# A change to a kernel

A Trainium2 kernel in raw Bass. Each change is traced through the code before it is run; then its result is given, and at the end why.

## The inputs

From the reference program:

~~~python
kernel_name = 'mk_decoder_preln_d1_seqx_r8_e365d6'
~~~

The reference program's inputs, by name, type and shape:

~~~text
x: float32 [8, 128, 512]
ctx_4096: float32 [8, 128, 512]
L0_attn_Wq: float32 [512, 512]
L0_attn_Wk: float32 [128, 512]
L0_attn_Wv: float32 [128, 512]
L0_attn_Wo: float32 [512, 512]
L0_xattn_Wq: float32 [512, 4096]
L0_xattn_Wk: float32 [512, 512]
L0_xattn_Wv: float32 [512, 512]
L0_xattn_Wo: float32 [4096, 512]
L0_ffn_gate_w: float32 [512, 8]
L0_ffn_up_w: float32 [512, 1024]
L0_ffn_down_w: float32 [1024, 512]
L0_ffn_fc1_w: float32 [512, 256]
L0_ffn_fc2_w: float32 [256, 512]
L0_ffn_expert_w: float32 [256, 256]
L0_ffn_ln_gamma: float32 [512]
L0_ffn_ln_beta: float32 [512]
~~~

## The kernel

This version passes the check below. Parts that the changes do not touch are left out, as marked.

~~~python
from contextlib import ExitStack
import numpy as np
import concourse.bass as bass
from concourse import mybir
F32 = mybir.dt.float32
F32R = mybir.dt.float32r
ALU = mybir.AluOpType
ACT = mybir.ActivationFunctionType
AX = mybir.AxisListType
P = 128
NB = 8
D = 512
KC = D // P
EPS = 1e-5
SH, SKV, SD = 32, 8, 16
SG = SH // SKV
S_SCALE = 1.0 / float(np.sqrt(SD))
MASKED = -float(2.0 ** 126)
XH, XKV, XD = 32, 4, 128
XG = XH // XKV
# ... lines 21 to 27 left out
def decoder_layer(nc, x, ctx, s_wq, s_wk, s_wv, s_wo, x_wq, x_wk, x_wv, x_wo, gate_w, up_w, down_w,
                  fc1_w, fc2_w, expert_w, gamma, beta, rope, out):
    with ExitStack() as stack:
# ... lines 31 to 33 left out
        for region, size in (("X", 16 * KB), ("XT", 32 * KB), ("WQ", 32 * KB), ("WO", 32 * KB),
# ... lines 35 to 38 left out
        def sb(name, region, kb, shape, dt=F32):
            return nc.alloc_sbuf_tensor_at(name, [P, *shape], dt, offset=at[region] + int(kb * KB))
# ... lines 41 to 45 left out
        rope_t = sb("rope_t", "C", 1, [4 * SD])
# ... lines 47 to 51 left out
        bd_mask = sb("bd_mask", "C", 1.53125, [SG])
        bd_half = sb("bd_half", "C", 1.9375, [2, SG])
# ... lines 54 to 59 left out
        XTh = sb("XTh", "XT", 0, [KC, NB * P], F32R)
        XTl = sb("XTl", "XT", 16, [KC, NB * P], F32R)
        SQh = sb("SQh", "WO", 0, [KC, D], F32R)
        SQl = sb("SQl", "WO", 8, [KC, D], F32R)
        SOh = sb("SOh", "WO", 16, [SG, D], F32R)
        SOl = sb("SOl", "WO", 24, [SG, D], F32R)
# ... lines 66 to 69 left out
        SKVh = sb("SKVh", "KV", 0, [KC, 2 * P], F32R)
        SKVl = sb("SKVl", "KV", 4, [KC, 2 * P], F32R)
# ... lines 72 to 94 left out
        VBW = P + SD
        Vbdh = sb("Vbdh", "F", 0, [SKV * VBW], F32R)
        Vbdl = sb("Vbdl", "F", 4.5, [SKV * VBW], F32R)
        OTh, OTl = PTah[:, 0, :], PTal[:, 0, :]
        rope_q1 = sb("rope_q1", "WQ", 12, [KC, P])
        rope_q2 = sb("rope_q2", "WQ", 14, [KC, P])
        q_rot = sb("q_rot", "WQ", 28, [KC, P])
        rope_k1 = sb("rope_k1", "WQ", 30, [P])
# ... lines 103 to 109 stand in the diff
        WQh = sb("WQh", "WQ", 0, [XG, KC, P], F32R)
        WQl = sb("WQl", "WQ", 16, [XG, KC, P], F32R)
        WOh = sb("WOh", "WO", 0, [XG, D], F32R)
        WOl = sb("WOl", "WO", 16, [XG, D], F32R)
        Qh = sb("Qh", "Q", 0, [2, XG, KEYS], F32R)
        Ql = sb("Ql", "Q", 16, [2, XG, KEYS], F32R)
        Oh = sb("Oh", "O", 0, [2, XG, P], F32R)
        Ol = sb("Ol", "O", 8, [2, XG, P], F32R)
        KV = sb("KV", "KV", 0, [3, 1024], F32R)
# ... lines 119 to 129 left out
        DNh = sb("DNh", "XT", 0, [IC, D], F32R)
        DNl = sb("DNl", "XT", 16, [IC, D], F32R)
# ... lines 132 to 159 left out
        kv_scratch = nc.dram_tensor("kv_scratch", (XKV, NB, P, 1024), F32, kind="Internal").ap()
        bank = [stack.enter_context(nc.psum_tensor(f"bank{i}", [P, 512], F32)) for i in range(8)]
        def split3(pe, dst, lh, ll, rh, rl, start, stop):
            pe.matmul(dst, lh, rh, start=start, stop=False)
            pe.matmul(dst, lh, rl, start=False, stop=False)
            return pe.matmul(dst, ll, rh, start=False, stop=stop)
        ld_x0, ld_x, ld_q, ld_kv, ld_o, ld_xk, ld_xv, ld_rope = (sem(n) for n in (
            "ld_x0", "ld_x", "ld_q", "ld_kv", "ld_o", "ld_xk", "ld_xv", "ld_rope"))
        ld_cx = [sem(f"ld_cx{i}") for i in range(4)]
        st_u = [sem(f"st_u{i}") for i in range(SLOTS)]
        g_const, g_rstd1, g_rstd, g_kbd, g_norm, g_xk, g_xv = (sem(n) for n in (
            "g_const", "g_rstd1", "g_rstd", "g_kbd", "g_norm", "g_xk", "g_xv"))
        pe_w, pe_xn, pe_ct, pe_ht, pe_qkv, pe_u, pe_qk, pe_s, pe_pt, pe_pv, pe_wo = (sem(n) for n in (
            "pe_w", "pe_xn", "pe_ct", "pe_ht", "pe_qkv", "pe_u", "pe_qk", "pe_s", "pe_pt", "pe_pv", "pe_wo"))
        a_w, a_xn, a_ct, a_ht, a_v, a_u, a_qk, a_exp, a_pt, a_o = (sem(n) for n in (
            "a_w", "a_xn", "a_ct", "a_ht", "a_v", "a_u", "a_qk", "a_exp", "a_pt", "a_o"))
        a_wog, a_xk, a_xv = sem("a_wog"), sem("a_xk"), sem("a_xv")
        v_ptl_half, v_ol_half = sem("v_ptl_half"), sem("v_ol_half")
        v_c, v_w, v_st, v_xn, v_xnl, v_ctl, v_htl, v_rt, v_qr, v_vl, v_ul, v_qkl, v_kbd, v_nb, \
            v_rec, v_ptl, v_ol, v_x2, v_st2, v_xn2 = (sem(n) for n in (
                "v_c", "v_w", "v_st", "v_xn", "v_xnl", "v_ctl", "v_htl", "v_rt", "v_qr", "v_vl", "v_ul",
# ... lines 181 to 226 left out
        def raw_view(slot, dst):
            v = raw[:, slot, :]
            if len(dst.shape) == 3:
                v = v.rearrange("p (k n) -> p k n", k=dst.shape[1])
            return v
        def targets(kind, i):
            if kind == "wo":
                return WOh[:, i, :], WOl[:, i, :]
# ... lines 235 to 255 stand in the diff
            return 1 + max(n for n, (kind, i, _, part, _) in enumerate(UNITS)
                           if part == 0 and i == (b if kind == "v" else b // 4))
        block = stack.enter_context(nc.Block())
# ... lines 259 to 268 stand in the diff
            sp.dma_start(rawO[:], s_wo.rearrange("(m p) n -> p m n", p=P)).then_inc(ld_o, 16)
            sp.dma_start(rawXV[:], x_wv.rearrange("(k p) n -> p k n", p=P)).then_inc(ld_xv, 16)
            sp.dma_start(x_res[:, 1:, :], x[1:].rearrange("b t d -> t b d")).then_inc(ld_x, 16)
            for b in range(4, NB):
                sp.wait_ge(pe_ct, b - 3)
                sp.dma_start(cx[:, b - 4, :], ctx[b]).then_inc(ld_cx[b - 4], 16)
            def store_unit(n):
                kind, i, g, part, _ = UNITS[n]
                slot = n % SLOTS
                sp.wait_ge(v_ul, n + 1)
                for hl in range(2):
                    src = f32(KVst[:, slot, hl, :])
                    if kind == "k":
                        at_k = hl * KEYS + part * P
                        sp.dma_start(kv_scratch[g, 4 * i:4 * i + 4, :, at_k:at_k + P].rearrange("b p n -> p b n"),
                                     src.rearrange("p (b n) -> p b n", n=P)).then_inc(st_u[slot], 16)
                    else:
                        at_v = (2 + hl) * KEYS + part * P
                        sp.dma_start(kv_scratch[:, i, :, at_v:at_v + P].rearrange("g p n -> p g n"),
                                     src.rearrange("p (g n) -> p g n", n=P)).then_inc(st_u[slot], 16)
            def stored(count):
                for slot in range(SLOTS):
                    sp.wait_ge(st_u[slot], stored_in(slot, count))
            for n in range(U_L0 - 3):
                store_unit(n)
# ... lines 294 to 309 stand in the diff
                store_unit(n)
            def first_loads(g):
                for n in range(4):
                    src = wo_src(g, n)
                    sp.wait_ge(b_g_w, W0 + WPG * g + n - 3)
                    sp.dma_start(raw[:, n, :], src).then_inc(b_ld[n], 16)
            first_loads(0)
            for n in range(U_E0 + 2, NU):
                store_unit(n)
            stored(NU)
            def group(g, last):
# ... lines 321 to 324 left out
                for k in range(DUOS):
                    for n, (step, kind, i) in enumerate(w_loads):
                        if step == k and n >= 4:
                            sp.wait_ge(b_g_w, W0 + WPG * g + n - 3)
                            dst = targets(kind, i)[0]
                            src = (wo_src(g, i) if kind == "wo" else wq_src(g + 1, i) if kind == "wq"
                                   else ffn_chunks[i][0])
                            sp.dma_start(raw_view(n % 4, dst), src).then_inc(b_ld[n % 4], 16)
                    if k == 26 and not last:
                        first_loads(g + 1)
                    for done, gg, b in kv_loads:
                        if done == k + 1:
                            sp.wait_ge(b_pe_pv, DUOS * g + done)
                            sp.dma_start(f32(KV[:, b % 3, :]), kv_scratch[gg, b]).then_inc(b_kv[b % 3], 16)
            for g in range(XKV):
                group(g, g == XKV - 1)
            sp.wait_ge(b_pe_wo, PB * NB * XKV + 1)
            sp.dma_start(gam[:], gamma.partition_broadcast(P)).then_inc(c_ld, 16)
            sp.dma_start(bet[:], beta.partition_broadcast(P)).then_inc(c_ld, 16)
            sp.sem_inc(c_out[0], 16)
            sp.sem_inc(c_out[1], 16)
            with sp.Fori(0, NB // 2) as c:
                for t in range(2):
                    tile = sp.snap(2 * c + t)
                    sp.wait_ge(c_v_n, 6 * c + 3 * t + 9)
                    sp.dma_start(out[tile], yo[:, t, :]).then_inc(c_out[t], 16)
            sp.wait_ge(c_out[0], 16 * (NB // 2) + 16)
            sp.wait_ge(c_out[1], 16 * (NB // 2) + 16)
        @block.gpsimd
        def _(gp):
# ... lines 355 to 368 left out
            gp.affine_select(out=bd_half[:], in_=bd_half[:], compare_op=ALU.is_ge, fill=0.0, base=0,
                             pattern=[[-64, 2], [-SD, SG]], channel_multiplier=1).then_inc(g_const, 1)
            gp.wait_ge(g_const, 7)
            gp.affine_select(out=bd_half[:], in_=bd_half[:], compare_op=ALU.is_ge, fill=0.0, base=SD - 1,
                             pattern=[[64, 2], [SD, SG]], channel_multiplier=-1).then_inc(g_const, 1)
            gp.wait_ge(g_const, 8)
            gp.tensor_tensor(bd_mask[:], bd_half[:, 0, :], bd_half[:, 1, :], ALU.add).then_inc(g_const, 1)
            def diagonal_keys(b, ms):
                for m in ms:
                    gp.wait_ge(a_qk, 2 * b + 2)
                    src = f32(KTh[:, m, :]).unsqueeze(1).to_broadcast([P, SG, P])
                    gp.tensor_tensor(Kbdh[:, m, :].rearrange("p (c k) -> p c k", c=SG), src,
                                     bd_mask[:].unsqueeze(2).to_broadcast([P, SG, P]), ALU.mult).then_inc(g_kbd, 1)
            def lo_part(src, count, dst, hi):
                gp.wait_ge(b_a_w, count)
                gp.tensor_tensor(dst, src, f32(hi), ALU.subtract).then_inc(b_g_w, 1)
            def first_wq_lo(h):
                lo_part(raw_first[:, h, :].rearrange("p (k n) -> p k n", k=KC), h + 1, WQl[:, h, :, :], WQh[:, h, :, :])
            def normalise(b, j):
                gp.wait_ge(v_rec, SKV * b + j + 1)
                pj = Pa[:, j % PS, :].rearrange("p (c k) -> p c k", c=SG)
                gp.tensor_tensor(pj, pj, a_rec[:, SG * j:SG * j + SG].unsqueeze(2).to_broadcast([P, SG, P]),
                                 ALU.mult).then_inc(g_norm, 1)
            def batch(b, last):
                for j in range(2, SKV):
# ... lines 394 to 407 left out
            for kc in range(KC):
                gp.wait_ge(a_xk, kc + 1)
                gp.tensor_tensor(XKl[:, kc, :], rawXK[:, kc, :], f32(XKh[:, kc, :]), ALU.subtract).then_inc(g_xk, 1)
            gp.wait_ge(g_const, 9)
            diagonal_keys(0, range(KC))
            for kc in range(KC):
                gp.wait_ge(a_xv, kc + 1)
                gp.tensor_tensor(XVl[:, kc, :], rawXV[:, kc, :], f32(XVh[:, kc, :]), ALU.subtract).then_inc(g_xv, 1)
# ... lines 416 to 432 left out
            def group(g, last):
                chunks = chunk_steps(last)
                def split_weights(k):
                    for n, (step, kind, i) in enumerate(chunks):
                        if step == k:
                            hi, lo = targets(kind, i)
                            lo_part(raw_view(n % 4, lo), W0 + WPG * g + n + 1, lo, hi)
                for k in range(DUOS):
                    if k + 2 < DUOS:
                        norm(g, k + 2)
                    elif not last:
# ... lines 444 to 446 left out
                    split_weights(k)
                split_weights(DUOS)
            for g in range(XKV):
                group(g, g == XKV - 1)
# ... lines 451 to 453 left out
                    gp.wait_ge(c_v_n, 6 * c + 6)
                    gp.tensor_tensor(xb[:, t, :], x_res[:, 2 * c + t, :], bet[:], ALU.add).then_inc(c_g_xb, 1)
                for t in range(2 if last else 4):
                    inv_std(4 * c + t + 3)
            with gp.Fori(0, NB // 2 - 1) as c:
                pair(c, False)
            pair(NB // 2 - 1, True)
        @block.tensor
# ... lines 462 to 474 stand in the diff
                pe.wait_ge(v_xn, b + 1)
                for kc in range(KC):
                    op = pe.transpose(bank[0][:, kc * P:(kc + 1) * P], xn[:, kc * P:(kc + 1) * P], ident[:])
                op.then_inc(pe_xn, 1)
            def q_product(kcs):
                for kc in kcs:
                    op = split3(pe, bank[1][:], xnTh[:, kc, :], xnTl[:, kc, :], SQh[:, kc, :], SQl[:, kc, :],
                                kc == 0, kc == KC - 1)
                if KC - 1 in kcs:
                    op.then_inc(pe_qkv, 1)
            def kv_product(kcs):
                for kc in kcs:
                    op = split3(pe, bank[0][:, 0:2 * P], xnTh[:, kc, :], xnTl[:, kc, :], SKVh[:, kc, :],
                                SKVl[:, kc, :], kc == 0, kc == KC - 1)
                if KC - 1 in kcs:
                    op.then_inc(pe_qkv, 1)
            def turn_qk(b):
                pe.wait_ge(v_qr, 2 * b + 2)
                for m in range(KC):
                    op = pe.transpose(bank[1][:, m * P:(m + 1) * P], q_rot[:, m, :], ident[:])
                op.then_inc(pe_qk, 1)
                for m in range(KC):
                    op = pe.transpose(bank[4][:, m * P:(m + 1) * P], kr[:, m * P:(m + 1) * P], ident[:])
                op.then_inc(pe_qk, 1)
            def turn_context(b):
                pe.wait_ge(ld_cx[b % 4], 16 * (b // 4) + 16)
                for kc in range(KC):
                    op = pe.transpose(bank[CBANK[b]][:, kc * P:(kc + 1) * P], cx[:, b % 4, kc * P:(kc + 1) * P], ident[:])
                op.then_inc(pe_ct, 1)
            def turn_latents(b):
                pe.wait_ge(v_xn2, b + 1)
# ... lines 506 to 517 stand in the diff
                                    XTh[:, kc, cols], XTl[:, kc, cols], kc == 0, kc == KC - 1)
                    else:
# ... lines 520 to 526 stand in the diff
                    pe.wait_ge(a_exp, SKV * b + 2 * m - 1)
                for bk, _ in halves:
                    pe.matmul(bk[:].rearrange("p (c k) -> p c k", c=SG), ident_r[:],
                              mask_r[:].unsqueeze(1).to_broadcast([P, SG, P]), start=True, stop=False)
                pe.wait_ge(g_kbd, KC * b + m + 1)
                for bk, rows in halves:
                    pe.matmul(bk[:], QTh[rows, m, :], Kbdh[rows, m, :], start=False, stop=False)
                pe.wait_ge(v_qkl, 2 * b + 1)
                for bk, rows in halves:
                    pe.matmul(bk[:], QTl[rows, m, :], Kbdh[rows, m, :], start=False, stop=False)
                pe.wait_ge(v_kbd, KC * b + m + 1)
                for bk, rows in halves:
                    pe.matmul(bk[:], QTh[rows, m, :], Kbdl[rows, m, :], start=False, stop=True).then_inc(pe_s, 1)
# ... lines 540 to 544 left out
                                XTh[:, kc, pair * KEYS:(pair + 1) * KEYS], XTl[:, kc, pair * KEYS:(pair + 1) * KEYS],
                                kc == 0, kc == KC - 1)
                op.then_inc(b_pe_q, 1)
            def first_queries(heads):
                for h in heads:
                    queries(h + 1, h, 0, QBANK[h // 2])
            def batch(b, last):
                def turn(j):
# ... lines 553 to 559 stand in the diff
                                          Pa[:, j % PS, c * P:(c + 1) * P], ident[:])
                    op.then_inc(pe_pt, 1)
                def values(j):
                    if j == SKV - 1:
                        for n, split in enumerate((v_ptl_half, v_ptl)):
                            pe.wait_ge(split, SKV * b + SKV if n else b + 1)
                            cols = slice(n * KEYS, (n + 1) * KEYS)
# ... lines 567 to 570 left out
                    pe.wait_ge(v_ptl, SKV * b + j + 1)
                    if j == 0:
                        pe.wait_ge(v_vl, b + 1)
                        pe.wait_ge(v_ul, U_B0 + 2 * b)
                    op = split3(pe, bank[7][:], Vbdh[:, j * P:(j + 1) * P], Vbdl[:, j * P:(j + 1) * P],
                                PTah[:, j % 2, :], PTal[:, j % 2, :], j == 0, False)
                for j in range(SKV):
# ... lines 578 to 584 stand in the diff
                            if b:
                                pe.wait_ge(v_htl, b)
                            else:
                                pe.wait_ge(v_ctl, 6)
                            turn_xn(b + 1)
                        scores(b, 2)
                    if j == 2 and not last:
                        pe.wait_ge(v_xnl, b + 2)
                        pe.wait_ge(v_ul, U_B0 + 2 * b + 1)
                        q_product((0, 1))
                    if j == 3:
                        scores(b, 3)
                        if not last:
                            q_product((2, 3))
                    if j == 4 and not last:
                        kv_product(range(KC))
# ... lines 601 to 607 stand in the diff
                        values(j - 1)
                values(SKV - 1)
                if not last:
# ... lines 611 to 617 stand in the diff
                    op = split3(pe, bank[6][:], OTh[:, g * P:(g + 1) * P], OTl[:, g * P:(g + 1) * P], SOh[:, g, :],
                                SOl[:, g, :], g == 0, g == SG - 1)
                op.then_inc(pe_wo, 1)
                if not last:
                    scores(b + 1, 1)
                unit(U_E0 - 1 if last else U_B0 + 2 * b + 1)
                if not last:
# ... lines 625 to 676 stand in the diff
                b, i = k // PB, k % PB
                slot = b % 3
                if i == 0:
                    pe.wait_ge(b_kv[slot], 16 * ((3 if slot < 2 else 2) * g + b // 3 + 1))
                if b % 2 == 0:
                    pe.wait_ge(b_v_q, 4 + 16 * g + 4 * (b // 2) - 4 + i + 1)
                for h in range(2):
# ... lines 684 to 709 left out
            unit(U_E0)
            unit(U_E0 + 1)
            pe.wait_ge(v_x2, NB)
            unit(U_E0 + 2)
            unit(U_E0 + 3)
            unit(U_E0 + 4)
# ... lines 716 to 718 left out
            pe.wait_ge(v_ul, U_E0 + 1)
# ... lines 720 to 730 left out
            def group(g, last):
                for k in range(DUOS):
                    if k + 2 < DUOS or not last:
                        if k + 2 < DUOS:
                            if k:
                                pe.wait_ge(b_a_exp, DUOS * g + k)
                            elif g:
# ... lines 738 to 751 left out
                    if k < DUOS - XG or not last:
                        if k % 2 == 0:
                            pe.wait_ge(b_v_q, 4 + 16 * g + k // 2)
                        if g == 0 and k == 0:
                            pe.wait_ge(v_ul, NU)
# ... lines 757 to 768 left out
            for g in range(XKV):
                group(g, g == XKV - 1)
            pe.wait_ge(b_g_w, W0 + WPG * (XKV - 1) + XG + NUP + NFC)
            pe.wait_ge(c_v_g0, 3)
            def pair(c, last):
# ... lines 774 to 785 left out
                for n in range(IC // 2):
# ... lines 787 to 799 left out
                    if n == 1:
                        pe.wait_ge(b_g_w, W0 + WPG * (XKV - 1) + XG + NUP + NFC + 1)
# ... lines 802 to 818 left out
                pe.wait_ge(b_g_w, W0 + WPG * (XKV - 1) + XG + NF)
                pe.wait_ge(b_v_x, NB * XKV + 1)
# ... lines 821 to 826 left out
                    op.then_inc(c_pe_y, 1)
            with pe.Fori(0, NB // 2 - 1) as c:
                pair(c, False)
            pair(NB // 2 - 1, True)
        @block.scalar
        def _(act):
            def hi(dst, src):
# ... lines 834 to 843 stand in the diff
            def xn_hi(b):
                act.wait_ge(pe_xn, b + 1)
                hi(xnTh[:], bank[0][:].rearrange("p (k n) -> p k n", k=KC)).then_inc(a_xn, 1)
            def values_hi(b):
                act.wait_ge(pe_qkv, 2 * b + 2)
                hi(Vbdh[:].rearrange("p (j c) -> p j c", c=VBW)[:, :, 0:SD],
                   bank[0][:, P:2 * P].rearrange("p (j d) -> p j d", j=SKV)).then_inc(a_v, 1)
            def qk_hi(b):
                act.wait_ge(pe_qk, 2 * b + 1)
                hi(QTh[:], bank[1][:].rearrange("p (k n) -> p k n", k=KC)).then_inc(a_qk, 1)
                act.wait_ge(pe_qk, 2 * b + 2)
                hi(KTh[:], bank[4][:].rearrange("p (k n) -> p k n", k=KC)).then_inc(a_qk, 1)
            def context_hi(b):
                act.wait_ge(pe_ct, b + 1)
                hi(XTh[:, :, b * P:(b + 1) * P],
                   bank[CBANK[b]][:].rearrange("p (k n) -> p k n", k=KC)).then_inc(a_ct, 1)
            def latents_hi(b):
                act.wait_ge(pe_ht, b + 1)
                act.wait_ge(pe_u, ctx_units(b))
                hi(XTh[:, :, b * P:(b + 1) * P], bank[0][:].rearrange("p (k n) -> p k n", k=KC)).then_inc(a_ht, 1)
            def unit_hi(n):
                act.wait_ge(pe_u, n + 1)
                if n >= SLOTS:
                    act.wait_ge(st_u[n % SLOTS], 32 * (n // SLOTS))
                hi(KVst[:, n % SLOTS, 0, :], bank[UNITS[n][4]][:]).then_inc(a_u, 1)
            def probs(b, j):
                act.wait_ge(v_nb, SKV * b + j + 1)
                if SKV * b + j >= PS:
                    act.wait_ge(pe_pt, SKV * b + j - PS + 1)
                for c in range(SG):
                    h = SG * j + c
                    op = act.activation(Pa[:, j % PS, c * P:(c + 1) * P], bank[2 + j % 3][:, c * P:(c + 1) * P],
                                        ACT.Exp, bias=a_nb[:, h:h + 1], scale=1.0, accum_out=a_sum[:, h:h + 1])
                op.then_inc(a_exp, 1)
            def first_wq(h):
                act.wait_ge(b_ld_first, 16 * XG)
                act.wait_ge(pe_s, SKV * NB)
                hi(WQh[:, h, :, :], raw_first[:, h, :].rearrange("p (k n) -> p k n", k=KC)).then_inc(b_a_w, 1)
            def batch(b, last):
                for j in range(SKV):
                    act.wait_ge(pe_pt, SKV * b + j + 1)
                    hi(PTah[:, j % 2, :], bank[5 + j % 2][:]).then_inc(a_pt, 1)
                    if j + 3 < SKV:
                        probs(b, j + 3)
                    if j == 0:
                        unit_hi(U_B0 + 2 * b)
                        if not last:
                            xn_hi(b + 1)
                    if j in LAST_STEPS and last:
                        unit_hi(LAST_STEPS[j])
                if not last:
                    qk_hi(b + 1)
                act.wait_ge(pe_pv, b + 1)
                hi(OTh, bank[7][:]).then_inc(a_o, 1)
                if not last:
                    values_hi(b + 1)
                    for j in range(3):
                        probs(b + 1, j)
# ... lines 902 to 914 stand in the diff
            act.wait_ge(ld_xk, 16)
# ... lines 916 to 946 stand in the diff
                act.wait_ge(b_ld[slot], 16 * loads)
                hi(hi_dst, raw_view(slot, hi_dst)).then_inc(b_a_w, 1)
            def probs_b(g, k):
                act.wait_ge(b_v_nb, DUOS * g + k + 1)
                for h in range(2):
                    op = act.activation(Pb[:, k % 4, h, :], bank[k % 3][:, h * KEYS:(h + 1) * KEYS], ACT.Exp,
                                        bias=b_nb[:, k % 4, h:h + 1], scale=X_SCALE,
# ... lines 954 to 959 left out
            for n in range(4):
                first_wq(4 + n)
                unit_hi(U_E0 + n)
            unit_hi(U_E0 + 4)
            act.wait_ge(pe_u, NU)
# ... lines 965 to 982 left out
            def group(g, last):
                chunks = chunk_steps(last)
                def split_weights(k):
                    for n, (step, kind, i) in enumerate(chunks):
                        if step == k:
                            if kind == "wo":
                                act.wait_ge(b_pe_wo, PB * NB * g + 1)
                            elif kind == "wq" or i < NUP:
                                act.wait_ge(b_pe_q, XG + DUOS * g + 17 + i)
                            elif i < NUP + NFC:
                                act.wait_ge(b_pe_s, DUOS * g + 24)
                            elif i == NUP + NFC:
                                act.wait_ge(b_pe_pv, DUOS * g + 24)
                            else:
                                act.wait_ge(b_pe_q, XG + DUOS * g + 24)
                            weight(n % 4, 4 * g + n // 4 + 1, targets(kind, i)[0])
                for k in range(DUOS):
                    act.wait_ge(b_pe_pt, DUOS * g + k + 1)
                    hi(PTh[:, k % 2, :], bank[3 + k % 2][:]).then_inc(b_a_pt, 1)
                    if k + 2 < DUOS:
# ... lines 1003 to 1011 stand in the diff
                split_weights(DUOS)
            for g in range(XKV):
                group(g, g == XKV - 1)
            def x3_hi(c):
                for t in range(2):
                    act.wait_ge(c_pe_x, 2 * c + t + 1)
                    hi(X3h[:, :, t * P:(t + 1) * P],
# ... lines 1019 to 1039 left out
        def _(dve):
            def lo(dst, src, hi_part):
                return dve.tensor_tensor(dst, src, f32(hi_part), ALU.subtract)
            dve.memset(f32(Vbdh[:]), 0.0).then_inc(v_c, 1)
            dve.memset(f32(Vbdl[:]), 0.0).then_inc(v_c, 1)
            dve.wait_ge(g_const, 6)
            dve.tensor_copy(ident_r[:], ident[:]).then_inc(v_c, 1)
            dve.tensor_copy(mask_r[:], mask_f[:]).then_inc(v_c, 1)
            def ln1_stats(b):
                dve.drain()
                dve.bn_stats(stats1[:], x_res[:, b, :])
                dve.drain()
                dve.bn_aggr(mv1[:], stats1[:])
                dve.drain()
# ... lines 1054 to 1064 stand in the diff
            def norm_stats(src, sem_st):
                dve.drain()
                dve.bn_stats(stats[:], src)
                dve.drain()
                dve.bn_aggr(mv[:], stats[:])
                dve.drain()
                dve.tensor_scalar(var_eps[:], mv[:, 1:2], EPS, None, ALU.add).then_inc(sem_st, 1)
            HD = SD // 2
# ... lines 1073 to 1081 left out
            def rotate(src, t1, t2, m, nh, table):
                cosf, sinf = rope_t[:, table:table + SD], rope_t[:, table + SD:table + 2 * SD]
                s4, a4, b4 = (t.rearrange("p (m h d) -> p m h d", m=m, d=SD) if len(t.shape) == 2 else
                              t.rearrange("p m (h d) -> p m h d", d=SD) for t in (src, t1, t2))
# ... lines 1086 to 1096 left out
            def rope_k_parts(b):
                dve.wait_ge(pe_qkv, 2 * b + 2)
                rotate(bank[0][:, 0:P], rope_k1[:], rope_k2[:], 1, SKV, 0)
            def rope_k_sum(b):
                dve.wait_ge(v_rt, 6 * b + 6)
                k1, k2 = (t[:].rearrange("p (j d) -> p j d", d=SD).unsqueeze(2).to_broadcast([P, SKV, SG, SD])
                          for t in (rope_k1, rope_k2))
                dve.tensor_tensor(kr[:].rearrange("p (j g d) -> p j g d", j=SKV, g=SG), k1, k2,
                                  ALU.add).then_inc(v_qr, 1)
            def values_lo(b):
                dve.wait_ge(a_v, b + 1)
                vv = [t[:].rearrange("p (j c) -> p j c", c=VBW)[:, :, 0:SD] for t in (Vbdl, Vbdh)]
                lo(vv[0], bank[0][:, P:2 * P].rearrange("p (j d) -> p j d", j=SKV), vv[1]).then_inc(v_vl, 1)
# ... lines 1110 to 1114 left out
            def diagonal_keys(b, ms):
                dve.wait_ge(v_qkl, 2 * b + 2)
                for m in ms:
                    dve.tensor_tensor(Kbdl[:, m, :].rearrange("p (c k) -> p c k", c=SG),
                                      f32(KTl[:, m, :]).unsqueeze(1).to_broadcast([P, SG, P]),
                                      bd_mask[:].unsqueeze(2).to_broadcast([P, SG, P]), ALU.mult).then_inc(v_kbd, 1)
            def context_lo(b):
                dve.wait_ge(a_ct, b + 1)
                cols = slice(b * P, (b + 1) * P)
                lo(XTl[:, :, cols], bank[CBANK[b]][:].rearrange("p (k n) -> p k n", k=KC),
                   XTh[:, :, cols]).then_inc(v_ctl, 1)
# ... lines 1126 to 1130 left out
            def unit_lo(n):
                dve.wait_ge(a_u, n + 1)
                lo(KVst[:, n % SLOTS, 1, :], bank[UNITS[n][4]][:], KVst[:, n % SLOTS, 0, :]).then_inc(v_ul, 1)
            def maxima(b, j):
                dve.wait_ge(pe_s, SKV * b + j + 1)
                hs = slice(SG * j, SG * j + SG)
                dve.tensor_reduce(a_nb[:, hs], bank[2 + j % 3][:].rearrange("p (c k) -> p c k", c=SG), AX.X,
                                  ALU.max, negate=True).then_inc(v_nb, 1)
            def reciprocals_a(b, j):
                dve.wait_ge(a_exp, SKV * b + j + 1)
                hs = slice(SG * j, SG * j + SG)
                dve.reciprocal(a_rec[:, hs], a_sum[:, hs]).then_inc(v_rec, 1)
            def batch(b, last):
                for j in range(SKV):
# ... lines 1145 to 1148 left out
                    dve.wait_ge(a_pt, SKV * b + j + 1)
                    if j < SKV - 1:
# ... lines 1151 to 1155 left out
                    if j < 4:
                        reciprocals_a(b, j + 2)
                    if j == 0:
                        unit_lo(U_B0 + 2 * b)
                    if last:
                        if j in LAST_STEPS:
                            unit_lo(LAST_STEPS[j])
                        if j in (3, 4):
                            reciprocals_a(b, j + 3)
# ... lines 1165 to 1171 left out
                    if j == 3:
                        rope_q(b + 1)
                        reciprocals_a(b, 6)
                    if j == 4:
                        rope_k_parts(b + 1)
                        reciprocals_a(b, 7)
# ... lines 1178 to 1182 left out
                dve.wait_ge(a_o, b + 1)
                for n, done in enumerate((v_ol_half, v_ol)):
                    cols = slice(n * KEYS, (n + 1) * KEYS)
                    lo(OTl[:, cols], bank[7][:, cols], OTh[:, cols]).then_inc(done, 1)
                if not last:
                    maxima(b + 1, 0)
                    diagonal_keys(b + 1, (1,))
                    maxima(b + 1, 1)
# ... lines 1191 to 1197 stand in the diff
                if not last:
                    reciprocals_a(b + 1, 1)
                    maxima(b + 1, 2)
                dve.wait_ge(g_rstd, b + 1)
                dve.tensor_scalar(xn2[:], x_res[:, b, :], mv[:, 0:1], rstd[:], ALU.subtract,
                                  ALU.mult).then_inc(v_xn2, 1)
                if not last:
                    diagonal_keys(b + 1, (2, 3))
                unit_lo(U_E0 - 1 if last else U_B0 + 2 * b + 1)
                latents_lo(b)
# ... lines 1208 to 1217 stand in the diff
            dve.wait_ge(ld_rope, 16)
# ... lines 1219 to 1238 stand in the diff
            unit_lo(3)
            dve.wait_ge(ld_x, 16)
            ln1_stats(1)
# ... lines 1242 to 1248 stand in the diff
                dve.wait_ge(b_pe_s, DUOS * g + k + 1)
                dve.tensor_reduce(b_max[:, k % 4, :], bank[k % 3][:].rearrange("p (h k) -> p h k", h=2), AX.X,
                                  ALU.max).then_inc(b_v_mx, 1)
                dve.wait_ge(b_v_mx, DUOS * g + k + 1)
                dve.tensor_scalar(b_nb[:, k % 4, :], b_max[:, k % 4, :], -X_SCALE, None, ALU.mult).then_inc(b_v_nb, 1)
            def reciprocals(g, k):
                dve.wait_ge(b_a_exp, DUOS * g + k + 1)
                dve.reciprocal(b_rec[:, k % 4, :], b_sum[:, k % 4, :]).then_inc(b_v_rec, 1)
# ... lines 1257 to 1278 left out
            for n in range(U_E0, NU):
                unit_lo(n)
# ... lines 1281 to 1323 left out
            for g in range(XKV):
                group(g, g == XKV - 1)
# ... lines 1326 to 1410 left out
~~~

## The check

Each version is built for the chip and then run in the instruction-level simulator with its race detector on. The run must end, and the outputs must be finite and agree with the reference within bounds. A version can fail by a data race, a semaphore race, a deadlock, NaN or inf, wrong values, a read of memory that it has not written, or a refusal by the build. The simulator fills memory that was never written with NaN and refuses most reads of bytes that still belong to an earlier tile.

## Change 1, to the kernel above

~~~diff
--- before.py
+++ after.py
@@ -103,7 +103,7 @@
         rope_k2 = sb("rope_k2", "WQ", 30.5, [P])
         rawQ = sb("rawQ", "O", 0, [KC, D])
         rawO = sb("rawO", "O", 8, [KC, D])
-        rawOg = sb("rawOg", "P", 0, [KC, D])
+        rawOg = sb("rawOg", "XT", 0, [KC, NB * P])
         rawKV = sb("rawKV", "P", 0, [2, D])
         rawXK = sb("rawXK", "Q", 8, [KC, D])
         rawXV = sb("rawXV", "Q", 24, [KC, D])
@@ -235,21 +235,21 @@
             if kind == "wq":
                 return WQh[:, i, :, :], WQl[:, i, :, :]
             return ffn_chunks[i][1:]
-        WBANK = (2, 3, 4, 5, 6, 7, 5, 0, 5, 0)
-        CBANK = (2, 3, 4, 5, 1, 0, 6, 1)
+        WBANK = (6, 7, 2, 3, 4, 5, 5, 0, 5, 1)
+        CBANK = (6, 7, 2, 3, 5, 0, 1, 6)
         QBANK = (2, 3, 5, 4)
         LN3_STEPS = (14, 16)
-        U_START = [("k", 0, g, 0, 6 + g % 2) for g in range(XKV)] + [("v", 0, None, 0, 7)]
+        U_START = [("k", 0, g, 0, 6 + g % 2) for g in range(XKV)]
         U_BATCH = [u for b in range(NB) for u in (
-            ("v", b + 1, None, 0, 1) if b < NB - 1 else ("v", 0, None, 1, 1),
+            ("v", b, None, 0, 1),
             ("k", 1, b, 0, 7) if b < XKV else ("k", 0, b - XKV, 1, 7))]
-        U_LAST = [("v", b, None, 1, (b + 1) % 2) for b in range(1, NB - 1)]
+        U_LAST = [("v", b, None, 1, b % 2) for b in range(NB - 1)]
         U_END = [("v", NB - 1, None, 1, 1)] + [("k", 1, g, 1, 7 - g % 2) for g in range(XKV)]
         UNITS = U_START + U_BATCH[:-1] + U_LAST + U_BATCH[-1:] + U_END
         NU = len(UNITS)
         U_B0, U_E0 = len(U_START), len(UNITS) - len(U_END)
         U_L0 = U_B0 + len(U_BATCH) - 1
-        LAST_STEPS = {2: U_L0, 4: U_L0 + 1, 5: U_L0 + 2, 6: U_L0 + 3, 7: U_L0 + 4}
+        LAST_STEPS = {1: U_L0, 2: U_L0 + 1, 4: U_L0 + 2, 5: U_L0 + 3, 6: U_L0 + 4, 7: U_L0 + 5}
         def stored_in(slot, count):
             return 32 * ((count - slot + SLOTS - 1) // SLOTS)
         def ctx_units(b):
@@ -259,10 +259,10 @@
         @block.sync
         def _(sp):
             sp.dma_start(x_res[:, 0, :], x[0]).then_inc(ld_x0, 16)
-            sp.dma_start(rope_t[:], rope).then_inc(ld_rope, 16)
-            sp.dma_start(rawQ[:], s_wq.rearrange("(m p) n -> p m n", p=P)).then_inc(ld_q, 16)
             sp.dma_start(rawKV[:, 0, :], s_wk).then_inc(ld_kv, 16)
             sp.dma_start(rawKV[:, 1, :], s_wv).then_inc(ld_kv, 16)
+            sp.dma_start(rawQ[:], s_wq.rearrange("(m p) n -> p m n", p=P)).then_inc(ld_q, 16)
+            sp.dma_start(rope_t[:], rope).then_inc(ld_rope, 16)
             for b in range(4):
                 sp.dma_start(cx[:, b, :], ctx[b]).then_inc(ld_cx[b], 16)
             sp.dma_start(rawXK[:], x_wk.rearrange("(k p) n -> p k n", p=P)).then_inc(ld_xk, 16)
@@ -294,16 +294,16 @@
             sp.wait_ge(pe_qkv, 2 * NB)
             for h in range(XG):
                 sp.dma_start(raw_first[:, h, :].rearrange("p (k n) -> p k n", k=KC), wq_src(0, h)).then_inc(b_ld_first, 16)
-            for n in range(U_L0 - 3, U_L0 + 2):
+            for n in range(U_L0 - 3, U_L0 + 3):
                 store_unit(n)
-            stored(U_L0 + 2)
+            stored(U_L0 + 3)
             for b in range(3):
                 sp.dma_start(f32(KV[:, b, :]), kv_scratch[0, b]).then_inc(b_kv[b], 16)
-            for n in range(U_L0 + 2, U_L0 + 5):
+            for n in range(U_L0 + 3, U_L0 + 6):
                 store_unit(n)
             sp.wait_ge(pe_pv, NB)
             sp.dma_start(gate_raw[:], gate_w.rearrange("(k p) n -> p k n", p=P)).then_inc(ld_gate, 16)
-            for n in range(U_L0 + 5, U_E0):
+            for n in range(U_L0 + 6, U_E0):
                 store_unit(n)
             sp.wait_ge(pe_ht, NB)
             for n in range(U_E0, U_E0 + 2):
@@ -462,13 +462,13 @@
         def _(pe):
             def turn_weights(n):
                 for m in range(KC):
-                    if n < 4:
-                        src = rawQ[:, m, n * P:(n + 1) * P]
+                    if n < 2:
+                        kc = 2 * n + m // 2
+                        src = rawKV[:, m % 2, kc * P:(kc + 1) * P]
                     elif n < 6:
-                        kc = 2 * (n - 4) + m // 2
-                        src = rawKV[:, m % 2, kc * P:(kc + 1) * P]
+                        src = rawQ[:, m, (n - 2) * P:(n - 1) * P]
                     else:
-                        src = rawOg[:, m, (n - 6) * P:(n - 5) * P]
+                        src = rawOg[:, m, (n - 2) * P:(n - 1) * P]
                     op = pe.transpose(bank[WBANK[n]][:, m * P:(m + 1) * P], src, ident[:])
                 op.then_inc(pe_w, 1)
             def turn_xn(b):
@@ -506,12 +506,16 @@
                 for kc in range(KC):
                     op = pe.transpose(bank[0][:, kc * P:(kc + 1) * P], xn2[:, kc * P:(kc + 1) * P], ident[:])
                 op.then_inc(pe_ht, 1)
-            def unit(n):
+            def unit(n, kcs=range(KC)):
                 kind, i, g, _, bk = UNITS[n]
                 before = [m for m in range(n) if UNITS[m][4] == bk]
                 if before:
                     pe.wait_ge(v_ul, before[-1] + 1)
-                for kc in range(KC):
+                for kc in kcs:
+                    if n == 0:
+                        pe.wait_ge(g_xk, kc + 1)
+                    if n == U_B0:
+                        pe.wait_ge(g_xv, kc + 1)
                     if kind == "k":
                         cols = slice(4 * i * P, (4 * i + 4) * P)
                         op = split3(pe, bank[bk][:], XKh[:, kc, g * XD:(g + 1) * XD], XKl[:, kc, g * XD:(g + 1) * XD],
@@ -520,7 +524,8 @@
                         cols = slice(i * P, (i + 1) * P)
                         op = split3(pe, bank[bk][:], XTh[:, kc, cols], XTl[:, kc, cols],
                                     XVh[:, kc, :], XVl[:, kc, :], kc == 0, kc == KC - 1)
-                op.then_inc(pe_u, 1)
+                if KC - 1 in kcs:
+                    op.then_inc(pe_u, 1)
             def scores(b, m):
                 halves = [(bank[2 + (2 * m + n) % 3], slice(64 * n, 64 * n + 64)) for n in range(2)]
                 if m:
@@ -553,7 +558,9 @@
                     pe.wait_ge(g_norm, SKV * b + j + 1)
                     if j >= 2:
                         pe.wait_ge(v_ptl, SKV * b + j - 1)
-                    elif j == 1 and b:
+                    elif b == 0:
+                        pe.wait_ge(v_ctl, (5, 8)[j])
+                    elif j == 1:
                         pe.wait_ge(v_x2, b)
                     for c in range(SG):
                         op = pe.transpose(bank[5 + j % 2][:, c * P:(c + 1) * P],
@@ -578,7 +585,7 @@
                     turn(j)
                     if j == 0:
                         if b == 0:
-                            pe.wait_ge(v_ctl, NB)
+                            pe.wait_ge(v_ctl, 7)
                         pe.wait_ge(v_qkl, 2 * b + 1)
                         unit(U_B0 + 2 * b)
                         if not last:
@@ -601,7 +608,7 @@
                     if j == 7 and not last:
                         turn_qk(b + 1)
                     if j in LAST_STEPS and last:
-                        if j == 2:
+                        if j == 1:
                             pe.wait_ge(v_htl, b)
                         unit(LAST_STEPS[j])
                     if j >= 1:
@@ -611,7 +618,7 @@
                     pe.wait_ge(a_exp, SKV * b + SKV)
                     scores(b + 1, 0)
                 else:
-                    unit(U_L0 + 5)
+                    unit(U_L0 + 6)
                 for g in range(SG):
                     if g % 2 == 0:
                         pe.wait_ge(v_ol if g else v_ol_half, b + 1)
@@ -625,52 +632,46 @@
                     pe.wait_ge(v_vl, b + 2)
                 else:
                     first_queries((0, 1))
-                    pe.wait_ge(v_ul, U_L0 + 5)
+                    pe.wait_ge(v_ul, U_L0 + 7)
                 turn_latents(b)
             pe.wait_ge(g_const, 6)
-            pe.wait_ge(ld_q, 16)
-            for n in range(4):
+            pe.wait_ge(ld_kv, 32)
+            for n in range(2):
                 turn_weights(n)
             turn_xn(0)
-            pe.wait_ge(ld_kv, 32)
-            for n in range(4, 6):
+            pe.wait_ge(ld_q, 16)
+            for n in range(2, 6):
                 turn_weights(n)
             for b in range(4):
                 pe.wait_ge(v_w, b + 1)
                 turn_context(b)
             pe.wait_ge(v_xnl, 1)
+            pe.wait_ge(v_w, 6)
             q_product(range(KC))
-            pe.wait_ge(v_w, 6)
             kv_product(range(KC))
             pe.wait_ge(v_ctl, 4)
-            pe.wait_ge(g_xk, KC)
-            unit(0)
-            turn_qk(0)
+            unit(0, (0, 1))
             pe.wait_ge(a_wog, KC)
             turn_weights(6)
+            turn_qk(0)
+            unit(0, (2, 3))
             unit(1)
+            pe.wait_ge(v_c, 4)
+            scores(0, 0)
             pe.wait_ge(v_vl, 1)
             turn_weights(7)
-            pe.wait_ge(v_c, 4)
-            scores(0, 0)
             pe.wait_ge(v_w, 7)
             turn_weights(8)
-            pe.wait_ge(v_w, 8)
             turn_weights(9)
             unit(2)
             scores(0, 1)
             unit(3)
+            pe.wait_ge(v_w, 10)
             turn_context(4)
-            pe.wait_ge(v_w, 10)
             turn_context(5)
+            turn_context(6)
             pe.wait_ge(v_ul, 3)
-            turn_context(6)
-            pe.wait_ge(v_ctl, 5)
             turn_context(7)
-            pe.wait_ge(g_xv, KC)
-            unit(4)
-            pe.wait_ge(v_ctl, 7)
-            pe.wait_ge(v_w, 10)
             for b in range(NB):
                 batch(b, b == NB - 1)
             def scores_b(g, k):
@@ -834,10 +835,10 @@
                 return act.activation(dst, src, ACT.Copy)
             def weight_a(n):
                 act.wait_ge(pe_w, n + 1)
-                if n < 4:
-                    dst = SQh[:, n, :]
+                if n < 2:
+                    dst = SKVh[:, 2 * n:2 * n + 2, :].rearrange("p k n -> p (k n)")
                 elif n < 6:
-                    dst = SKVh[:, 2 * (n - 4):2 * (n - 4) + 2, :].rearrange("p k n -> p (k n)")
+                    dst = SQh[:, n - 2, :]
                 else:
                     dst = SOh[:, n - 6, :]
                 hi(dst, bank[WBANK[n]][:]).then_inc(a_w, 1)
@@ -902,13 +903,13 @@
                 else:
                     for h in range(4):
                         first_wq(h)
-                    unit_hi(U_L0 + 5)
+                    unit_hi(U_L0 + 6)
                 unit_hi(U_E0 - 1 if last else U_B0 + 2 * b + 1)
                 latents_hi(b)
-            for n in range(4):
+            for n in range(2):
                 weight_a(n)
             xn_hi(0)
-            for n in range(4, 6):
+            for n in range(2, 6):
                 weight_a(n)
             for b in range(4):
                 context_hi(b)
@@ -916,31 +917,28 @@
             for kc in range(KC):
                 hi(XKh[:, kc, :], rawXK[:, kc, :]).then_inc(a_xk, 1)
             act.wait_ge(ld_o, 16)
-            act.wait_ge(pe_w, 6)
             for m in range(KC):
-                act.activation(rawOg[:, m, :].rearrange("p (g j d) -> p g j d", g=SG, j=SKV),
+                act.activation(rawOg[:, m, 4 * P:].rearrange("p (g j d) -> p g j d", g=SG, j=SKV),
                                rawO[:, m, :].rearrange("p (j g d) -> p g j d", j=SKV, g=SG),
                                ACT.Copy).then_inc(a_wog, 1)
-            unit_hi(0)
+            weight_a(6)
             qk_hi(0)
-            weight_a(6)
             act.wait_ge(v_c, 2)
             values_hi(0)
-            unit_hi(1)
-            weight_a(7)
-            weight_a(8)
-            weight_a(9)
-            probs(0, 0)
-            unit_hi(2)
-            probs(0, 1)
             act.wait_ge(ld_xv, 16)
             for kc in range(KC):
                 hi(XVh[:, kc, :], rawXV[:, kc, :]).then_inc(a_xv, 1)
+            unit_hi(0)
+            unit_hi(1)
+            probs(0, 0)
+            for n in range(7, 10):
+                weight_a(n)
+            unit_hi(2)
+            probs(0, 1)
             unit_hi(3)
+            probs(0, 2)
             for b in range(4, NB):
                 context_hi(b)
-            unit_hi(4)
-            probs(0, 2)
             for b in range(NB):
                 batch(b, b == NB - 1)
             def weight(slot, loads, hi_dst):
@@ -1003,9 +1001,9 @@
                         probs_b(g, k + 2)
                     elif not last:
                         probs_b(g + 1, k + 2 - DUOS)
-                    split_weights(k)
                     if k % 2 == 1 and (k < DUOS - XG or not last):
                         queries(4 + 16 * g + k // 2 + 1, (k % XG) // 2, (k // XG + 1) % 2)
+                    split_weights(k)
                     if k:
                         outputs(g, k - 1)
                 outputs(g, DUOS - 1)
@@ -1054,11 +1052,11 @@
                 dve.tensor_scalar(var1[:], mv1[:, 1:2], EPS, None, ALU.add).then_inc(v_st, 1)
             def weight_a(n):
                 dve.wait_ge(a_w, n + 1)
-                if n < 4:
-                    dst, h = SQl[:, n, :], SQh[:, n, :]
+                if n < 2:
+                    dst = SKVl[:, 2 * n:2 * n + 2, :].rearrange("p k n -> p (k n)")
+                    h = SKVh[:, 2 * n:2 * n + 2, :].rearrange("p k n -> p (k n)")
                 elif n < 6:
-                    dst = SKVl[:, 2 * (n - 4):2 * (n - 4) + 2, :].rearrange("p k n -> p (k n)")
-                    h = SKVh[:, 2 * (n - 4):2 * (n - 4) + 2, :].rearrange("p k n -> p (k n)")
+                    dst, h = SQl[:, n - 2, :], SQh[:, n - 2, :]
                 else:
                     dst, h = SOl[:, n - 6, :], SOh[:, n - 6, :]
                 lo(dst, bank[WBANK[n]][:], h).then_inc(v_w, 1)
@@ -1191,7 +1189,7 @@
                     values_lo(b + 1)
                     reciprocals_a(b + 1, 0)
                 else:
-                    unit_lo(U_L0 + 5)
+                    unit_lo(U_L0 + 6)
                 dve.wait_ge(pe_wo, b + 1)
                 dve.tensor_tensor(x_res[:, b, :], x_res[:, b, :], bank[6][:], ALU.add).then_inc(v_x2, 1)
                 norm_stats(x_res[:, b, :], v_st2)
@@ -1208,10 +1206,10 @@
             dve.wait_ge(ld_x0, 16)
             ln1_stats(0)
             ln1(0)
-            for n in range(4):
+            for n in range(2):
                 weight_a(n)
             ln1_lo(0)
-            for n in range(4, 6):
+            for n in range(2, 6):
                 weight_a(n)
             for b in range(4):
                 context_lo(b)
@@ -1219,20 +1217,19 @@
             rope_q(0)
             rope_k_parts(0)
             rope_k_sum(0)
-            unit_lo(0)
+            weight_a(6)
             qk_lo(0)
             dve.wait_ge(g_const, 9)
             diagonal_keys(0, (0, 1))
-            weight_a(6)
             values_lo(0)
+            unit_lo(0)
             unit_lo(1)
-            weight_a(7)
             maxima(0, 0)
             maxima(0, 1)
-            weight_a(8)
-            weight_a(9)
+            for n in range(7, 10):
+                weight_a(n)
+            reciprocals_a(0, 0)
             diagonal_keys(0, (2, 3))
-            reciprocals_a(0, 0)
             unit_lo(2)
             reciprocals_a(0, 1)
             maxima(0, 2)
@@ -1242,7 +1239,6 @@
             for b in range(4, NB):
                 context_lo(b)
             ln1(1)
-            unit_lo(4)
             for b in range(NB):
                 batch(b, b == NB - 1)
             def maxima_b(g, k):
~~~

### Trace

1. The hunks in order.
- `rawOg` moves from region "P" to "XT" offset 0, shape `[KC, NB * P]`, F32.
- `WBANK`, `CBANK` change; `U_START` loses its v unit; `U_BATCH` takes v unit b; `U_LAST` grows to 7; `LAST_STEPS` gains step 1.
- SP: load order rawKV, rawQ, rope; store ranges shift by one.
- PE `turn_weights`: n<2 rawKV, n<6 rawQ, else `rawOg` columns `(n-2)*P`.
- PE `unit` gains `kcs` and waits on `g_xk`, `g_xv`.
- PE `turn`: b==0 waits `v_ctl` (5, 8); batch waits `v_ctl` 7; last-batch indices shift.
- PE, ACT, DVE prologues reordered; `weight_a` indices follow; `unit(4)` leaves the prologues; ACT drops `wait_ge(pe_w, 6)`; ACT `split_weights(k)` moves after `queries`.

2. Unit counts. Old: U_B0=5, U_L0=20, U_E0=27, NU=32. New: U_B0=4, U_L0=19, U_LAST 19..25, unit 26, U_E0=27, NU=32. Store ranges 0..15, 16..21, 22..24, 25..26 are contiguous. `ctx_units(b)` for b=0 gives 5 (v0 is unit 4), made at j==0 of batch 0, before `latents_hi(0)`. `kv_scratch[0, 0..2]` needs v part 1 of 0..2, units 19..21, covered by `stored(22)`; k part 1 of g=0 is unit 13. Consistent.

3. Last batch banks. Units 19..25 use banks 0,1,0,1,0,1,0. Unit 19 at j==1 waits `v_htl, 7`, releasing bank 0 and XT latents 0..6. Unit 20 follows unit 18 on bank 1 through the `before` wait. `turn_latents(7)` writes bank 0 after `v_ul, U_L0 + 7` = 26, i.e. unit 25 read. Closed.

4. `rawOg` aliasing. Its layout equals `XTh`; columns 4P.. are the slots of contexts 4..7. ACT writes them after `context_hi(0..3)`, which fill only columns 0..4P; units 0..3 read columns 0:512. PE reads `rawOg` in `turn_weights(6..9)` after `a_wog, KC`. `context_hi(4)` overwrites after `pe_ct, 5`, and `turn_context(4)` follows `turn_weights(9)` on PE; the Trainium skill, "PSUM — Partial Sum Buffer", states matmuls complete in program order. The `pe_w, 6` wait guarded `rawKV` in "P", no longer shared. ACT write over ACT write: `context_hi(4)` waits `pe_ct, 5`, downstream of `a_wog, 4`. Ordered.

5. Prologue banks, start. Weights 0,1 go to 6,7; 2..5 to 2..5. `turn_context(b)` writes 6,7,2,3 after `v_w, b+1`, the readers of weights 0..3 in those banks. `q_product` now waits `v_w, 6`. `unit(0)` writes bank 6 after `v_ctl, 4`; `turn_weights(6)` bank 5 and `turn_qk(0)` bank 4 are freed by `v_w, 6`. The split accumulation in bank 6 has only writes to banks 5, 1, 4 in between, so its bits survive.

6. `scores(0, 0)` writes banks 2,3, freed by `v_ctl, 4`. `turn_weights(7)` writes bank 0 after `v_vl, 1`, and DVE ran `rope_k_parts(0)` earlier. `turn_weights(8)` bank 5 waits `v_w, 7`. Is `turn_weights(9)` into bank 1 safe? Bank 1 holds Q^T, read by `qk_hi(0)` and `qk_lo(0)`. `scores(0, 0)` waits `v_qkl, 1` and `v_kbd, 1` (whose producer waits `v_qkl, 2`), and `g_kbd, 1` implies `a_qk, 2`. Closed by those lines.

7. `scores(0, 1)` writes banks 4 and 2 after `a_exp, 1` (8·0+2−1). `probs(0, 0)` waits `v_nb, 1`, so bank 2's readers are done; bank 4's K^T readers were covered in step 6.

8. `turn_context(4..6)` write banks 5, 0, 1 after `v_w, 10`, readers of weights 8, 7, 9. `turn_context(7)` writes bank 6 after `v_ul, 3` (unit 2 in bank 6). Closed.

9. Batch 0. `turn(0)` writes bank 5 after `v_ctl, 5`; `turn(1)` bank 6 after `v_ctl, 8`. `unit(4)` bank 1 after `v_ctl, 7` (context 6). `turn_xn(1)` bank 0 after `v_ctl, 6` (context 5). `values(0)` writes bank 7 after `v_ul, 4` (unit 3). Unit 5 is k for i=1, reading contexts 4..7 including `XTl`; `turn(1)` already waited `v_ctl, 8`. Unit 4+2b reads context b.

10. Deadlock, ACT order: weight 6, `qk_hi(0)`, `values_hi(0)`, XV hi, units 0,1, `probs(0,0)`, weights 7..9. PE `unit(0, (2,3))` needs `g_xk`, fed by early `a_xk`. `scores(0,0)` needs `g_kbd` (after `qk_hi`) and `v_kbd` (DVE after `weight_a(6)`, `qk_lo`): reachable, since `turn_qk` needs `rope_k_sum`, which precedes `weight_a(6)`. `probs(0,0)` needs `maxima(0,0)`, after `unit_lo(0,1)`, after `unit_hi(0,1)`, after `pe_u, 2`: PE does unit 1 before scores. Weights 7..9 on PE need `v_vl, 1`, `v_w, 7`, both early. `unit(2)` waits `v_ul, 1`. No cycle.

11. Continuing. DVE `weight_a(7..9)` follows ACT's after `probs(0,0)`; `reciprocals_a(0,0)`, `diagonal_keys(0,(2,3))`, `unit_lo(2)`: `unit_hi(2)` needs `pe_u, 3`, and `st_u` if n ≥ SLOTS; the SLOTS value is left out, but `store_unit` needs only `v_ul` of earlier units. SP reaches the stores only after `pe_ct, 4`, met early. `maxima(0,2)` needs `pe_s, 3` from `scores(0,1)`: `v_kbd, 2` early, `a_exp, 1` early. ACT `unit_hi(3)` then `probs(0,2)` needs `maxima(0,2)`, which precedes `unit_lo(3)` and needs `reciprocals_a(0,1)` after `probs(0,1)`. `context_hi(4..7)` follow; `turn_context(7)` needs `v_ul, 3`. `ld_cx` for 4..7 need `pe_ct` 1..4. All satisfiable.

12. Moved XV hi. ACT writes `XVh` earlier, after `values_hi(0)`. The allocation of `XVh` is left out. `rawXV` at "Q" 24 is loaded unconditionally. At that point ACT has waited `pe_qkv, 2` and `pe_qk, 2`, so prologue weight reads of `rawQ` and `rawKV` are finished. GpSimd writes `XVl` after `a_xv`; `unit(4)` waits `g_xv` per kc.

13. GpSimd order: XK lo, `diagonal_keys(0, range(KC))`, XV lo; no new wait cycle, as `a_xv` comes after `a_qk, 2`.

14. `v_w, 10` for `SO` before the output projection remains in the PE prologue. The dropped `v_ctl, 7` at the prologue's end is replaced per step 9, and the dropped `v_w, 10` by the one before `turn_context(4)`.

15. ACT phase B: `split_weights(k)` after `queries`. `queries` waits on PE query products; PE's waits for weights are in left-out lines. Step assignments in `chunk_steps` are unseen. GpSimd does `norm` before `split_weights(k)`, and the weight splits at step k wait on `b_pe_q` counts anyway; the counters `b_a_w` keep their order.

16. Legality: ACT writes F32 into bytes later named F32R `XTh`; `context_hi` rewrites them under `XTh` before any F32R matmul reads them. Transposes read F32 `rawOg` with `ident`, F32 throughout.

17. Every changed bank reuse has a matching wait, unit counts agree, and no cycle appears in printed lines. The riskiest new access is `context_hi(4)` overwriting `rawOg` in "XT", closed by `act.wait_ge(pe_ct, b + 1)` with `turn_context(4)` behind `turn_weights(9)` and `v_w, 10`. Residual risk sits in the unseen `XVh` placement and phase B waits. The forecast is a pass.

Verdict before the run: it passes the check (chance of passing: 73 in 100).

### Result

The version passed the check. It also gave the right result on a Trainium2 chip.

## Why change 1 passed

A near version failed with a data race:

~~~text
PsumBankConflict: PSUM bank conflict (core 0): DVE READ(bank0) and the earlier Activation READ(bank0) both use PSUM bank 0, partitions 0-31, and nothing orders them: the earlier instruction is Activation instruction #20 and engine DVE is only synchronized with Activation instructions through #11.
Prior Instruction I-9479 : ACT Activation wait:S[pe_qkv]>=2 out=[dt.float32r@Vbdh_99_set:[[1152, 128], [144, 8], [1, 16]]] in=[dt.float32@bank0_set+128:[[512, 128], [1, 128]], 0, 1, 0] func=ActivationFunctionType.Copy  update:S[a_v]++1
[cut]
~~~

From that version to this one:

~~~diff
--- before.py
+++ after.py
@@ -922,8 +922,8 @@
                                rawO[:, m, :].rearrange("p (j g d) -> p g j d", j=SKV, g=SG),
                                ACT.Copy).then_inc(a_wog, 1)
+            weight_a(6)
+            qk_hi(0)
             act.wait_ge(v_c, 2)
             values_hi(0)
-            weight_a(6)
-            qk_hi(0)
             act.wait_ge(ld_xv, 16)
             for kc in range(KC):
@@ -1218,9 +1218,9 @@
             rope_k_parts(0)
             rope_k_sum(0)
-            values_lo(0)
             weight_a(6)
             qk_lo(0)
             dve.wait_ge(g_const, 9)
             diagonal_keys(0, (0, 1))
+            values_lo(0)
             unit_lo(0)
             unit_lo(1)
~~~

The tightest spot is bank 0 after `kv_product`: ScalarE's `values_hi(0)` reads `bank[0][:, P:2 * P]`, VectorE's `rope_k_parts(0)` reads `bank[0][:, 0:P]`, and each has only `pe_qkv` at 2 as its own PE wait. The Trainium skill, "PSUM — Partial Sum Buffer", states that two engines in one bank and quadrant collide, read against read and on disjoint columns too; the message applies the same rule.

`qk_hi(0)` standing ahead of `values_hi(0)` keeps them apart. It waits `pe_qk, 1`, raised by `turn_qk(0)` after `v_qr, 2`; `rope_k_sum(0)` increments `v_qr` after `v_rt, 6` (the increments inside `rotate` are left out). The original kernel had the same order, and so does `batch`.

The near version ran `values_hi(0)` before `qk_hi(0)`. The message's I-9479 is that copy: it waits `pe_qkv>=2`, reads `bank0_set+128`, writes `Vbdh`. The counts fit: six weights, `xn_hi(0)` and four `context_hi` make #11, the last that VectorE waited for in `context_lo(3)`; four `XKh` and four `rawOg` copies bring `values_hi(0)` to #20. The VectorE instruction is cut from the message; it is likely a read in `rope_k_parts(0)`, since `values_lo(0)` waits `a_v`. The near version on a chip: not run.

The trace in hindsight. One clause is false: step 15 says that the weight splits at step k wait on `b_pe_q` counts, but in the printed `split_weights` of ScalarE the "wo" splits wait on `b_pe_wo`, and some of the `ffn_chunks` splits wait on `b_pe_s` or `b_pe_pv`. The verdict did not turn on it. Steps 5 to 9 carried the forecast by closing the TensorE rewrites of a bank that they name. The trace missed the risk that the near version exposes: it tested writers against readers, and did not pair `values_hi(0)` with `rope_k_parts(0)` as two readers of bank 0. Step 12 noted that ScalarE had waited `pe_qk, 2` by then, but used it only for the weight reads. Steps 11 (`SLOTS`), 12 (placement of `XVh`) and 15 (phase B waits, `chunk_steps`) rested on left-out lines; the pass settles those doubts for the check, and the chip run gave the right result.

To carry over. When ScalarE or VectorE steps are reordered in a raw Bass kernel, list for each PSUM bank the reads by both engines, disjoint columns included, and find the semaphore chain that orders each pair. The chain may run through a wait of a neighbouring call, so moving a read ahead of that call removes it.
